# A change to a kernel

A Trainium2 kernel in raw Bass. Each change is traced through the code before it is run; then its result is given, and at the end why.

## The inputs

From the reference program:

~~~python
kernel_name = 'mk_prb_d2_jaxref_r4_de5c35'
~~~

The reference program's inputs, by name, type and shape:

~~~text
L0_attn_x: float32 [8, 512, 256]
L0_attn_Wq: float32 [256, 1024]
L0_attn_Wk: float32 [256, 1024]
L0_attn_Wv: float32 [256, 1024]
L0_attn_Wproj: float32 [1024, 256]
L0_attn_q_rms_w: float32 [64]
L0_attn_k_rms_w: float32 [64]
L0_attn_omega: float32 [16]
L0_attn_u: float32 [16, 64]
L0_ffn_gate_w: float32 [32, 256]
L0_ffn_gate_b: float32 [32]
L0_ffn_w1: float32 [32, 257, 1024]
L0_ffn_w2: float32 [32, 1025, 256]
L1_attn_W_K: float32 [256, 256]
L1_attn_W_V: float32 [256, 256]
L1_attn_W1: float32 [64, 256]
L1_attn_W2: float32 [256, 64]
L1_attn_m1: float32 [64, 256]
L1_attn_m2: float32 [256, 64]
L1_ffn_router_w: float32 [16, 256]
L1_ffn_router_b: float32 [16]
L1_ffn_w1: float32 [1024, 256]
L1_ffn_b1: float32 [1024]
L1_ffn_w2: float32 [256, 1024]
L1_ffn_b2: float32 [256]
~~~

## The kernel

This version passes the check below. Parts that the changes do not touch are left out, as marked.

~~~python
import math
from collections import namedtuple
from contextlib import ExitStack
import concourse.bass as bass
import concourse.mybir as mybir
F32 = mybir.dt.float32
F32R = mybir.dt.float32r
U32 = mybir.dt.uint32
ALU = mybir.AluOpType
ACT = mybir.ActivationFunctionType
AX = mybir.AxisListType
P = 128
# ... lines 13 to 15 left out
class Signal:
    def __init__(self, ctx, nc, name, per, unit=1):
        self.per, self.unit = per, unit
        self.sem = ctx.enter_context(nc.semaphore(name))
    def at(self, turn, n=None):
        n = self.per if n is None else n
        return max(turn * (self.per * self.unit) + n * self.unit, 0)
# ... lines 23 to 25 left out
        self.sem = ctx.enter_context(nc.semaphore(name))
# ... lines 27 to 30 left out
def share(nc, ctx, name, *sets):
    out, most = [], 0
    for tiles in sets:
# ... lines 34 to 36 left out
    ctx.enter_context(nc.sbuf_tensor(name, [P, most], F32))
# ... lines 38 to 41 left out
def build(nc, t, out):
    x_in = t["L0_attn_x"]
    B, T, C = x_in.shape
    NT = T // P
# ... lines 46 to 49 left out
    F = t["L0_ffn_w1"].shape[2]
# ... lines 51 to 55 left out
    GRP = P // E
# ... lines 57 to 63 left out
    with ExitStack() as whole:
        def sb_in(ctx):
            return lambda name, shape, dt=F32: ctx.enter_context(nc.sbuf_tensor(name, shape, dt))
        def banks(ctx, n, name):
            return [ctx.enter_context(nc.psum_tensor(f"{name}{i}", [P, 512], F32)) for i in range(n)]
        sb = sb_in(whole)
        ident = sb("ident", [P, P])
        merged = sb("merged", [P, KC, E, B])
        half = sb("half", [P, 16])
        carrier = whole.enter_context(nc.semaphore("carrier"))
        with ExitStack() as ctx, nc.Block() as block:
            s_zero = ctx.enter_context(nc.semaphore("s_zero"))
            @block.gpsimd
            def _(eng):
                eng.memset(ident[:, :], 0.0).then_inc(s_zero, 1)
                eng.memset(half[:, :], -0.5)
                eng.wait_ge(s_zero, 1)
                eng.affine_select(out=ident[:, :], in_=ident[:, :], compare_op=ALU.not_equal, fill=1.0,
                                  base=0, pattern=[[-1, P]], channel_multiplier=1)
        g = dict(nc=nc, B=B, T=T, C=C, NT=NT, KC=KC, H=H, D=D, HP=HP, E=E, F=F, NB=NB, HC=HC, M1=M1, TOPK=TOPK, GRP=GRP,
                 sb_in=sb_in, banks=banks, ident=ident, merged=merged, half=half, carrier=carrier,
# ... lines 85 to 91 left out
    KC, HP, NT, T, C, H, D = (g[k] for k in ("KC", "HP", "NT", "T", "C", "H", "D"))
# ... lines 93 to 133 left out
def route_tokens(nc, t, g):
    B, T, C, NT, KC, E, H, D = (g[k] for k in ("B", "T", "C", "NT", "KC", "E", "H", "D"))
    ident, merged, half = g["ident"], g["merged"], g["half"]
# ... lines 137 to 142 left out
    with ExitStack() as ctx:
# ... lines 144 to 200 left out
        with nc.Block() as block:
            @block.sync
            def _(eng):
                def get(b):
                    eng.dma_start(x[b % SLOTS][:, :, :], t["L0_attn_x"][b].rearrange("(n p) c -> p n c", p=P)).then_inc(load[b % SLOTS].sem, 16)
                get(0)
                eng.dma_start(gate_in[:, :], t["L0_ffn_gate_w"]).then_inc(gate_load.sem, 16)
                eng.dma_start(gate_b[:, :], t["L0_ffn_gate_b"].unsqueeze(1)).then_inc(gate_load.sem, 16)
                get(1)
                get(2)
# ... lines 211 to 218 left out
                for b in range(B):
                    put(b)
                    if b + 3 < B:
                        eng.wait_ge(xn_done.sem, xn_done.at(b))
                        get(b + 3)
# ... lines 224 to 230 left out
            def _(eng):
                eng.wait_ge(gate_load.sem, gate_load.at(0))
                for k in range(KC):
                    m = eng.transpose(bP[:, k * E:(k + 1) * E], gate_in[:, k * P:(k + 1) * P], ident[0:E, 0:E])
                m.then_inc(gate_t.sem, 1)
                def turn_x(b):
                    eng.wait_ge(lo_done.sem, lo_done.at(b - 2))
                    eng.wait_ge(xn_done.sem, xn_done.at(b))
                    for k in range(KC):
                        for n in range(NT):
                            m = eng.transpose(bT[b % 2][k][:, n * P:(n + 1) * P], xn[b % SLOTS][:, n, k * P:(k + 1) * P], ident[:, :])
                        m.then_inc(pe_xT.sem, 1)
                def gate(b):
# ... lines 244 to 247 left out
                    for k in range(KC):
                        eng.wait_ge(lo_done.sem, lo_done.at(b, k + 1))
                        for w, a in ((gT_hi, x_lo), (gT_lo, x_hi), (gT_hi, x_hi)):
                            m = eng.matmul(bL[0:E, :], w[:, k, :], a[:, k, :], start=start,
                                           stop=(k == KC - 1 and w is gT_hi and a is x_hi))
                            start = False
                    m.then_inc(pe_gate.sem, 1)
                def turn_pick(b):
                    eng.wait_ge(pick_done.sem, pick_done.at(b))
                    eng.wait_ge(pickT_done.sem, pickT_done.at(b - 1))
                    for n in range(NT):
                        m = eng.transpose(bP[:, n * E:(n + 1) * E], pick[:, b % 2, n * P:(n + 1) * P], ident[0:E, 0:E])
# ... lines 260 to 353 left out
            def _(eng):
                def power(b):
# ... lines 356 to 358 left out
                    eng.tensor_tensor(rstd[:, u, :], var[:, u, :], half[:, 0:NT], ALU.pow).then_inc(rstd_done.sem, 1)
# ... lines 360 to 390 left out
                for b in range(B):
# ... lines 392 to 395 left out
                    if b == 2:
                        eng.wait_ge(u_max.sem, u_max.at(0))
                        eng.tensor_tensor(ss[:, :], ss[:, :], half[:, 0:H], ALU.pow).then_inc(u_rs.sem, 1)
# ... lines 399 to 500 left out
def attend(nc, t, out, g):
    B, T, C, NT, KC, H, D, HP, E, F, GRP = (g[k] for k in (
        "B", "T", "C", "NT", "KC", "H", "D", "HP", "E", "F", "GRP"))
    merged, eo_d = g["merged"], g["eo_d"]
    FW = F // GRP
    NF = FW // P
    NTURN = B * HP
# ... lines 508 to 510 left out
    ident = g["ident"]
# ... lines 512 to 519 left out
    with ExitStack() as ctx:
# ... lines 521 to 532 left out
        shift32 = sb("shift32", [P, NT, 2])
        qT = sb("qT", [P, T])
        kT = sb("kT", [P, T])
        scores, hidden = share(
            nc, ctx, "area_p",
            tuple((f"prob{u}{h}", [P, off[NT]], F32) for u in range(2) for h in range(2)) + (
                ("probT0", [P, off[NT]], F32), ("probT1", [P, off[NT]], F32), ("v", [P, 3, NT, P], F32)),
            (("hT_hi", [P, HC, T], F32R), ("hT_lo", [P, HC, T], F32R), ("mem", [M1 + 1, T], F32)))
        prob = [[scores[f"prob{u}{h}"] for h in range(2)] for u in range(2)]
        probT = [scores[f"probT{h}"] for h in range(2)]
        v = scores["v"]
        low = sb("low", [P, 2 * NT])
        den = sb("dens", [P, 2 * NT])
        rec = sb("rec", [P, 2 * NT])
        area_y = sb("area_y", [P, HP * T])
        yT = area_y[:, :].rearrange("p (h n) -> p h n", h=HP)
        xr = sb("xr", [P, NT, C])
        lnv = sb("lnv", [P, NT * 4])
        r0 = sb("r0", [P, NT * 4])
        nw = sb("nw", [P, NT * 4])
        area_w1 = sb("area_w1", [P, KC * F])
        w1 = area_w1[:, :].rearrange("p (k f) -> p k f", k=KC)
        bias1 = sb("bias1", [P, FW])
        area_w2 = sb("area_w2", [P, GRP * NF * C])
        w2 = area_w2[:, :].rearrange("p (j c) -> p j c", j=GRP * NF)
        hid = sb("hid", [P, 2, FW])
        hidT = sb("hidT", [P, NF, P])
        eo = sb("eo", [P, C])
# ... lines 561 to 570 stand in the diff
        w1_load, w2_load, eo_store = ev("w1_load", 1, 16), ev("w2_load", 1, 16), ev("eo_store", 1, 16)
        bias1_load, bias2_load, biased = ev("bias1_load", GRP, 16), ev("bias2_load", 1, 16), ev("biased", 1)
        pe_q, pe_t, pe_s, pe_y, pe_o = ev("pe_q", NT), ev("pe_t", 3), ev("pe_s", 8), ev("pe_y", 1), ev("pe_o", 4)
        pe_p0, pe_p1 = ev("pe_p0", 3), ev("pe_p1", 3)
        pe_h, pe_hT, pe_eo = ev("pe_h", 1), ev("pe_hT", 1), ev("pe_eo", 1)
        raw_A, squared, r0_done, gate_exp = ev("raw_A", NT - 1), ev("squared", 1), ev("r0_done", 2), ev("gate_exp", 2)
        kT_done, kaug_done, exp_done = ev("kT_done", 1), ev("kaug_done", 1), ev("p_exp", 8)
        pt0_A, pt1_A, y_done, hid_done = ev("pt0_A", 2), ev("pt1_A", 2), ev("y_done", 1), ev("hid_done", 1)
        raw_D, ssd, newton, norm_done = ev("raw_D", 1), ev("ssd", 2), ev("newton", 3), ev("norm_done", 1)
        gate_in, gate_g, qT_done, maxed = ev("gate_in", 2), ev("gate_g", 1), ev("qT_done", 1), ev("maxed", 8)
        rec_done, p_done, pt0_D, pt1_D = ev("rec_done", 2), ev("p_done", 2), ev("pt0_D", 1), ev("pt1_D", 1)
        o_done, hidT_done, eo_done = ev("o_done", 4), ev("hidT_done", 1), ev("eo_done", 1)
        aug_done, v_done = ev("aug_done", 6), ev("v_done", 1)
        tok_done = ev("tok_done", 1)
        pe_prep = ev("pe_prep", 1)
        prep_hi, prep_done, spread_set, prepared = ev("prep_hi", 1), ev("prep_done", 1), ev("spread_set", 4), ev("prepared", 1)
        def begins_in(s):
            return 2 * (s // 4) + s % 4 if s < NTURN and s % 4 < 2 else None
        def ends_in(s):
            return 2 * (s // 4) + s % 4 - 2 if s < NTURN and s % 4 >= 2 else None
        l2 = g["l2_weights"]
        up_hi, up_lo, downT_hi, downT_lo = (l2[k] for k in ("up_hi", "up_lo", "downT_hi", "downT_lo"))
        readT_hi, readT_lo, spread, shutT = (l2[k] for k in ("readT_hi", "readT_lo", "spread", "shutT"))
        sp, m1T, rT, number = (l2[k] for k in ("sp", "m1T", "rT", "number"))
        jobs = [((m1T[:, :, :],), M1, [m1n[:, k * P:(k + 1) * P] for k in range(KC)]),
                ((rT[:, :, :],), NB, [rn[:, k * P:(k + 1) * P] for k in range(KC)]),
                ((backT[0:M1, :],), P, [m2n[:, k, :] for k in range(KC)])]
        for k in range(KC):
# ... lines 599 to 606 left out
        def filled(n):
            dst, width, srcs = jobs[n]
            rows, cols = dst[0].shape[0], width * len(srcs or (0,) * KC)
            view = bQ[n % 2][0:rows, 0:cols]
            return view.rearrange("p (a b) -> p a b", b=dst[0].shape[2]) if len(dst[0].shape) == 3 else view
        jobs_at = {(NTURN - 2, 0): (0, 1), (NTURN - 2, 1): (2, 3), (NTURN - 2, 2): (4,), (NTURN - 2, 3): (5,),
                   (NTURN - 1, 0): (6,), (NTURN - 1, 1): (7,), (NTURN - 1, 2): (8,), (NTURN - 1, 3): (9,),
                   (NTURN, 0): (10,), (NTURN, 1): (11,)}
        second = second_layer(nc, t, out, dict(
            g, ctx=ctx, up_hi=up_hi, up_lo=up_lo, downT_hi=downT_hi, downT_lo=downT_lo, readT_hi=readT_hi, readT_lo=readT_lo,
            spread=spread, shutT=shutT, rT=rT, number=number, area_raw=area_raw, area_sq=area_sq, hidden=hidden,
            area_y=area_y, area_w1=area_w1, area_w2=area_w2, bF=bS[0:2], bR=bS[2], bU=bQ, bD=bR[0:2], bMem=bR[2],
            x1_stored=xr_store, prepared=prepared))
        with nc.Block() as block:
            @block.sync
            def _(eng):
# ... lines 623 to 626 left out
                def load_w1(m):
# ... lines 628 to 630 left out
                    for j in range(GRP):
                        eng.dma_start(bias1[j * E:(j + 1) * E, :], t["L0_ffn_w1"][m, C, j * FW:(j + 1) * FW].partition_broadcast(E)).then_inc(
                            bias1_load.sem, 16)
                def load_w2(m):
                    eng.wait_ge(pe_eo.sem, pe_eo.at(m - 1))
# ... lines 636 to 656 left out
                for s in range(NTURN + 1):
                    b = s // HP
                    if begins_in(s) is not None and begins_in(s) + 1 < E:
# ... lines 660 to 671 left out
                    if ends_in(s) is not None:
                        store_eo(ends_in(s))
                        if ends_in(s) + 1 < E:
                            load_w2(ends_in(s) + 1)
# ... lines 676 to 687 left out
            def _(eng):
                def project(j, n):
                    if n == 0:
                        eng.wait_ge(xT_load[(j // HP) % 2].sem, xT_load[(j // HP) % 2].at(j // HP // 2 - 1))
                        eng.wait_ge(raw_A.sem, raw_A.at(j - 1, 2))
                    elif n == 1:
                        eng.wait_ge(raw_A.sem, raw_A.at(j - 1, 3))
                    elif n == 2:
                        eng.wait_ge(raw_D.sem, raw_D.at(j))
                    else:
                        eng.wait_ge(raw_A.sem, raw_A.at(j, 1))
                    start = True
                    for k in range(KC):
                        for a, w in ((xT_lo, w_hi), (xT_hi, w_lo), (xT_hi, w_hi)):
                            m = eng.matmul(bQ[n % 2][:, 0:W], a[:, (j // HP) % 2, k, n * P:(n + 1) * P], w[:, k, j % HP, :],
                                           start=start, stop=(k == KC - 1 and a is xT_hi and w is w_hi))
                            start = False
                    m.then_inc(pe_q.sem, 1)
                def scores(c):
                    for h in range(2):
                        i, at = place[c, h]
                        rows = slice(h * D, (h + 1) * D)
                        eng.matmul(bS[i][:, at:at + (c + 1) * P], qT[rows, c * P:(c + 1) * P], kT[rows, 0:(c + 1) * P],
                                   start=True, stop=False)
                    for h in range(2):
                        i, at = place[c, h]
                        rows = slice(h * D, (h + 1) * D)
                        m = eng.matmul(bS[i][:, at:at + (c + 1) * P], qaug[rows, c * P:(c + 1) * P],
                                       kaug[rows, 0:(c + 1) * P], start=False, stop=True)
# ... lines 717 to 733 stand in the diff
                    for n in range(NT):
                        m = eng.transpose(bR[0][:, n * P:(n + 1) * P], qkn[:, n, 0:P], ident[:, :])
                    m.then_inc(pe_t.sem, 1)
                def turn_k(j):
                    for n in range(NT):
                        m = eng.transpose(bR[1][:, n * P:(n + 1) * P], qkn[:, n, P:2 * P], ident[:, :])
                    m.then_inc(pe_t.sem, 1)
                def turn_aug(j):
                    eng.wait_ge(aug_done.sem, aug_done.at(j))
                    eng.wait_ge(y_done.sem, y_done.at(j - 2))
                    for n in range(NT):
                        m = eng.transpose(bR[2][0:AG, n * P:(n + 1) * P], ag[:, n, :].bitcast(F32), ident[:, :])
                    m.then_inc(pe_t.sem, 1)
                def turn_p(s, h, i):
                    chunks, pe_p = ((0,), (1,), (2, 3))[i], (pe_p0, pe_p1)[h]
                    at = 0
                    for kc in chunks:
                        for c in range(kc, NT):
                            m = eng.transpose(bR[i][:, at:at + P],
                                              prob[s % 2][h][:, off[c] + kc * P:off[c] + (kc + 1) * P], ident[:, :])
                            at += P
                    m.then_inc(pe_p.sem, 1)
                def turn_p0(s):
                    eng.wait_ge(p_done.sem, p_done.at(s, 1))
                    for i in range(3):
                        turn_p(s, 0, i)
                def turn_p1(s):
                    eng.wait_ge(p_done.sem, p_done.at(s, 2))
                    eng.wait_ge(pt0_A.sem, pt0_A.at(s, 1))
                    turn_p(s, 1, 0)
                    eng.wait_ge(pt0_D.sem, pt0_D.at(s))
                    turn_p(s, 1, 1)
                    eng.wait_ge(pt0_A.sem, pt0_A.at(s, 2))
                    turn_p(s, 1, 2)
                def values(s):
                    eng.wait_ge(v_done.sem, v_done.at(s))
                    eng.wait_ge(pt1_D.sem, pt1_D.at(s))
                    eng.wait_ge(pt1_A.sem, pt1_A.at(s))
                    for kc in range(NT):
                        for h in range(2):
                            m = eng.matmul(bY[h * D:(h + 1) * D, kc * P:T], v[:, s % 3, kc, h * D:(h + 1) * D],
                                           probT[h][:, offT[kc]:offT[kc + 1]], start=(kc == 0), stop=(kc == NT - 1))
                    m.then_inc(pe_y.sem, 1)
                def hidden(m, s):
                    eng.wait_ge(maxed.sem, maxed.at(s, 4))
                    eng.wait_ge(tok_done.sem, tok_done.at(m))
                    eng.wait_ge(w1_load.sem, w1_load.at(m))
                    for k in range(KC):
                        for j in range(GRP):
                            p = eng.matmul(bX[j * E:(j + 1) * E, 0:FW], tok[:, k, :], w1[:, k, j * FW:(j + 1) * FW],
# ... lines 784 to 795 stand in the diff
                        for j in range(GRP):
                            p = eng.matmul(bX[j * E:(j + 1) * E, 0:C], hidT[:, f, j * E:(j + 1) * E],
                                           w2[:, j * NF + f, :], start=(f == 0), stop=(f == NF - 1))
                    p.then_inc(pe_eo.sem, 1)
                def output(b, n):
                    if n == 0:
                        eng.wait_ge(y_done.sem, y_done.at(b * HP + HP - 1))
                    if n >= 2:
                        eng.wait_ge(o_done.sem, o_done.at(b, n - 1))
                    elif b < B - 1:
                        eng.wait_ge(raw_A.sem, raw_A.at(b * HP + HP + 2, n + 2))
                    else:
                        eng.wait_ge(prep_done.sem, prep_done.at(len(jobs) - 1))
                    for h in range(HP):
                        m = eng.matmul(bQ[n % 2][:, 0:C], yT[:, h, n * P:(n + 1) * P], w_proj[:, h, :],
                                       start=(h == 0), stop=(h == HP - 1))
                    m.then_inc(pe_o.sem, 1)
                def prepare(s, slot):
                    for n in jobs_at.get((s, slot), ()):
                        dst, width, srcs = jobs[n]
                        if n == 0:
                            eng.wait_ge(g["l1_load"], 9 * 16)
                            eng.wait_ge(raw_A.sem, raw_A.at(NTURN - 1))
                        eng.wait_ge(prep_done.sem, prep_done.at(n - 2))
                        if srcs is None:
                            for k in range(KC):
                                for kk in range(KC):
                                    m = eng.matmul(bQ[n % 2][:, k * M1:(k + 1) * M1], wk[:, kk, k * P:(k + 1) * P],
                                                   m1T[:, kk, :], start=(kk == 0), stop=(kk == KC - 1))
                        else:
                            for i, src in enumerate(srcs):
                                rows, cols = src.shape
                                m = eng.transpose(bQ[n % 2][0:cols, i * width:(i + 1) * width], src, ident[0:rows, 0:rows])
                        m.then_inc(pe_prep.sem, 1)
                for j in range(2):
                    for n in range(NT):
                        project(j, n)
                turn_q(0)
                turn_k(0)
                turn_aug(0)
                for s in range(NTURN + 1):
                    if s < NTURN:
                        eng.wait_ge(qT_done.sem, qT_done.at(s))
                        eng.wait_ge(kT_done.sem, kT_done.at(s))
                        eng.wait_ge(kaug_done.sem, kaug_done.at(s))
                        scores_3(s)
                    else:
                        eng.wait_ge(y_done.sem, y_done.at(s - 2))
                    if s > 0:
                        turn_p0(s - 1)
                    if s + 2 < NTURN:
# ... lines 847 to 867 stand in the diff
                    if s + 1 < NTURN:
# ... lines 869 to 876 stand in the diff
                    if 0 < s < NTURN and s % HP == 0:
                        for n in range(NT):
                            output(s // HP - 1, n)
                second.tensor(eng, lambda n: output(B - 1, n))
            @block.scalar
            def _(eng):
                eng.preload_act_table_set("natural_log_exp_and_others")
                def take_raw(j, n):
                    eng.wait_ge(pe_q.sem, pe_q.at(j, n + 1))
                    if n == 1:
                        eng.wait_ge(v_done.sem, v_done.at(j - 2))
                        eng.wait_ge(norm_done.sem, norm_done.at(j - 2))
                        eng.wait_ge(gate_in.sem, gate_in.at(j - 2))
                    eng.activation(raw[:, j % 2, n, :], bQ[n % 2][:, 0:W], ACT.Copy).then_inc(raw_A.sem, 1)
                def square(j):
                    eng.wait_ge(raw_A.sem, raw_A.at(j))
                    eng.wait_ge(raw_D.sem, raw_D.at(j))
                    eng.wait_ge(ssd.sem, ssd.at(j - 1, 1))
                    eng.activation(sq[:, :, :], raw[:, j % 2, :, 0:2 * P], ACT.Square).then_inc(squared.sem, 1)
                def rsqrt(j):
                    eng.wait_ge(ssd.sem, ssd.at(j))
                    eng.activation(lnv[:, :], ss[:, :], ACT.Ln).then_inc(r0_done.sem, 1)
                    eng.wait_ge(newton.sem, newton.at(j - 1))
                    eng.wait_ge(r0_done.sem, r0_done.at(j, 1))
                    eng.activation(r0[:, :], lnv[:, :], ACT.Exp, scale=-0.5).then_inc(r0_done.sem, 1)
                def gate(j):
                    eng.wait_ge(gate_in.sem, gate_in.at(j))
                    eng.wait_ge(gate_g.sem, gate_g.at(j - 1))
# ... lines 905 to 907 left out
                def copy_k(j):
                    eng.wait_ge(pe_s.sem, pe_s.at(j - 1))
# ... lines 910 to 914 left out
                def exps(s, c):
                    if c == NT - 1:
                        eng.wait_ge(rec_done.sem, rec_done.at(s - 1))
                    for h in range(2):
                        i = order.index((c, h))
                        eng.wait_ge(maxed.sem, maxed.at(s, i + 1))
                        sl = prob[s % 2][h][:, off[c]:off[c + 1]]
                        eng.activation(sl, sl, ACT.Exp, scale=-1.0, bias=low[:, i:i + 1],
                                       accum_out=den[:, i:i + 1]).then_inc(exp_done.sem, 1)
                def copy_p(s, h, i):
                    pe_p, done = (pe_p0, pe_p1)[h], (pt0_A, pt1_A)[h]
                    if h == 0 and i == 0:
                        eng.wait_ge(pe_y.sem, pe_y.at(s - 1))
                    eng.wait_ge(pe_p.sem, pe_p.at(s, i + 1))
                    x, y = segT[i]
                    eng.activation(probT[h][:, x:y], bR[i][:, 0:y - x], ACT.Copy).then_inc(done.sem, 1)
                def copy_y(s):
                    eng.wait_ge(pe_o.sem, pe_o.at(s // HP - 1))
                    eng.wait_ge(pe_y.sem, pe_y.at(s))
                    eng.activation(yT[:, s % HP, :], bY[:, :], ACT.Copy).then_inc(y_done.sem, 1)
                def gelu(pair):
                    eng.wait_ge(biased.sem, biased.at(2 * pair + 1))
                    eng.activation(hid[:, :, :], hid[:, :, :], ACT.Gelu).then_inc(hid_done.sem, 1)
                    eng.preload_act_table_set("natural_log_exp_and_others")
                def prepare(s, slot):
                    for n in jobs_at.get((s, slot), ()):
                        if n in wide:
                            eng.wait_ge(pe_prep.sem, pe_prep.at(n))
                            eng.activation(jobs[n][0][0], filled(n), ACT.Copy).then_inc(prep_hi.sem, 1)
                for j in range(2):
                    for n in range(1, NT):
                        take_raw(j, n)
                    if j == 0:
                        square(0)
                        rsqrt(0)
                        gate(0)
                copy_k(0)
                copy_aug(0)
# ... lines 953 to 985 stand in the diff
                        copy_k(s + 1)
                        copy_aug(s + 1)
                    if s + 2 < NTURN:
                        take_raw(s + 2, 3)
                    prepare(s, 3)
                second.scalar(eng)
            @block.vector
            def _(eng):
                def take_raw(j):
                    eng.wait_ge(pe_q.sem, pe_q.at(j, 1))
                    eng.wait_ge(v_done.sem, v_done.at(j - 2))
                    eng.wait_ge(squared.sem, squared.at(j - 2))
                    eng.tensor_copy(raw[:, j % 2, 0, :], bQ[0][:, 0:W]).then_inc(raw_D.sem, 1)
                def mean_square(j):
                    eng.wait_ge(squared.sem, squared.at(j))
                    eng.tensor_reduce(ss[:, :], sq[:, :, :].rearrange("p n (i d) -> p (n i) d", d=D), AX.X,
                                      ALU.add).then_inc(ssd.sem, 1)
                    eng.wait_ge(ssd.sem, ssd.at(j, 1))
                    eng.tensor_scalar(ss[:, :], ss[:, :], 1.0 / D, EPS, ALU.mult, ALU.add).then_inc(ssd.sem, 1)
                def newton_step(j):
                    eng.wait_ge(r0_done.sem, r0_done.at(j))
                    eng.scalar_tensor_tensor(nw[:, :], r0[:, :], -0.5, r0[:, :], ALU.mult, ALU.mult).then_inc(newton.sem, 1)
                    eng.wait_ge(newton.sem, newton.at(j, 1))
                    eng.tensor_tensor(nw[:, :], nw[:, :], ss[:, :], ALU.mult).then_inc(newton.sem, 1)
                    eng.wait_ge(newton.sem, newton.at(j, 2))
                    eng.scalar_tensor_tensor(rs[:, :, :].rearrange("p n i -> p (n i)"), nw[:, :], 1.5,
                                             r0[:, :], ALU.add, ALU.mult).then_inc(newton.sem, 1)
                def gate_input(j):
                    eng.wait_ge(newton.sem, newton.at(j))
                    eng.wait_ge(raw_A.sem, raw_A.at(j))
                    eng.wait_ge(gate_exp.sem, gate_exp.at(j - 1))
                    eng.wait_ge(aug_done.sem, aug_done.at(j - 1, 1))
                    eng.tensor_tensor(gl[:, :, :], raw[:, j % 2, :, 3 * P:W], rs[:, :, 2:4], ALU.mult).then_inc(gate_in.sem, 1)
                    eng.wait_ge(gate_in.sem, gate_in.at(j, 1))
                    eng.scalar_tensor_tensor(ge[:, :, :], gl[:, :, :], -1.0, gl[:, :, :], ALU.mult, ALU.min).then_inc(gate_in.sem, 1)
                def gate(j):
                    eng.wait_ge(gate_exp.sem, gate_exp.at(j))
                    eng.scalar_tensor_tensor(gl[:, :, :], gl[:, :, :], 0.0, gp[:, :, :], ALU.max, ALU.add).then_inc(gate_g.sem, 1)
                def norm(j):
                    eng.wait_ge(pe_t.sem, pe_t.at(j - 1, 2))
                    eng.tensor_tensor(
                        qkn[:, :, :].rearrange("p n (i d) -> p n i d", d=D),
                        raw[:, j % 2, :, 0:2 * P].rearrange("p n (i d) -> p n i d", d=D),
                        rs[:, :, :].unsqueeze(3).to_broadcast([P, NT, 4, D]), ALU.mult).then_inc(norm_done.sem, 1)
                def copy_q(j):
                    eng.wait_ge(pe_s.sem, pe_s.at(j - 1))
                    eng.wait_ge(pe_t.sem, pe_t.at(j, 1))
                    eng.tensor_scalar(qT[:, :], bR[0][:, :], q_scale[:, 0:1], None, ALU.mult).then_inc(qT_done.sem, 1)
                def lows(s, c):
                    if c == NT - 1:
                        eng.wait_ge(pe_p1.sem, pe_p1.at(s - 2))
                        eng.wait_ge(exp_done.sem, exp_done.at(s - 1))
# ... lines 1038 to 1044 stand in the diff
                            accum_out=low[:, k:k + 1]).then_inc(maxed.sem, 1)
                def divide(s, half):
                    eng.wait_ge(exp_done.sem, exp_done.at(s, 4 * half + 4))
# ... lines 1048 to 1054 stand in the diff
                        if half == 1:
                            p.then_inc(p_done.sem, 1)
                def copy_p(s, h):
                    pe_p, done = (pe_p0, pe_p1)[h], (pt0_D, pt1_D)[h]
                    if h == 0:
                        eng.wait_ge(pe_y.sem, pe_y.at(s - 1))
# ... lines 1061 to 1070 stand in the diff
                    eng.wait_ge(pe_hT.sem, pe_hT.at(m - 2))
                    eng.tensor_tensor(hid[:, m % 2, :], bX[:, 0:FW], bias1[:, :], ALU.add).then_inc(biased.sem, 1)
# ... lines 1073 to 1079 stand in the diff
                    eng.wait_ge(bias2_load.sem, bias2_load.at(m))
                    eng.tensor_tensor(eo[:, :], bX[:, 0:C], bias2[:, :], ALU.add).then_inc(eo_done.sem, 1)
                def output(b, n):
                    eng.wait_ge(xr_load.sem, xr_load.at(b))
                    eng.wait_ge(pe_o.sem, pe_o.at(b, n + 1))
                    eng.tensor_tensor(xr[:, n, :], bQ[n % 2][:, 0:C], xr[:, n, :], ALU.add).then_inc(o_done.sem, 1)
                def prepare(s, slot):
                    for n in jobs_at.get((s, slot), ()):
                        dst = jobs[n][0]
                        eng.wait_ge(pe_prep.sem, pe_prep.at(n))
                        if n in wide:
                            eng.wait_ge(prep_hi.sem, prep_hi.at(wide.index(n)))
                            eng.tensor_tensor(dst[1], filled(n), dst[0].bitcast(F32), ALU.subtract).then_inc(prep_done.sem, 1)
                        else:
                            eng.tensor_copy(dst[0], filled(n)).then_inc(prep_done.sem, 1)
                    if (s, slot) == (NTURN, 1):
                        eng.wait_ge(prep_done.sem, prep_done.at(len(jobs) - 1))
                        for part in (readT_hi, readT_lo):
                            eng.tensor_scalar(part[:, :, M1:P], up_lo[:, :, 0, M1:P].bitcast(F32), 0.0, None, ALU.mult)
                        eng.wait_ge(spread_set.sem, spread_set.at(0))
                        eng.tensor_copy(spread[:, :, :], sp[:, :, :]).then_inc(prepared.sem, 1)
                take_raw(0)
                mean_square(0)
                newton_step(0)
                gate_input(0)
                norm(0)
                gate(0)
                take_raw(1)
                copy_q(0)
                for s in range(NTURN + 1):
                    if s < NTURN:
                        lows(s, 3)
                    if s > 0:
                        copy_p(s - 1, 0)
                    if s + 2 < NTURN:
                        take_raw(s + 2)
# ... lines 1116 to 1125 stand in the diff
                        norm(s + 1)
                        gate(s + 1)
# ... lines 1128 to 1140 stand in the diff
                    if s < NTURN:
                        divide(s, 1)
                    if ends_in(s) is not None:
                        copy_expert_output(ends_in(s))
                    prepare(s, 3)
                    if 0 < s < NTURN and s % HP == 0:
                        for n in range(NT):
                            output(s // HP - 1, n)
                second.vector(eng, lambda n: output(B - 1, n))
            @block.gpsimd
            def _(eng):
                def augment(j):
                    hp = j % HP
                    eng.wait_ge(gate_g.sem, gate_g.at(j))
                    eng.wait_ge(pe_t.sem, pe_t.at(j - 1, 3))
                    eng.tensor_tensor(slope32[:, :, :], gl[:, :, :],
                                      omega[:, hp * 2:hp * 2 + 2].unsqueeze(1).to_broadcast([P, NT, 2]),
                                      ALU.mult).then_inc(aug_done.sem, 1)
                    eng.wait_ge(aug_done.sem, aug_done.at(j, 1))
                    eng.tensor_tensor(shift32[:, :, :], slope32[:, :, :],
                                      pos[:, :].unsqueeze(2).to_broadcast([P, NT, 2]), ALU.mult).then_inc(aug_done.sem, 1)
                    eng.tensor_copy(ag[:, :, 0:AG:D], slope32[:, :, :]).then_inc(aug_done.sem, 1)
                    eng.wait_ge(aug_done.sem, aug_done.at(j, 3))
                    eng.tensor_tensor(ag[:, :, 1:AG:D], slope32[:, :, :], ag[:, :, 0:AG:D].bitcast(F32),
                                      ALU.subtract).then_inc(aug_done.sem, 1)
                    eng.tensor_copy(ag[:, :, 2:AG:D], shift32[:, :, :]).then_inc(aug_done.sem, 1)
                    eng.wait_ge(aug_done.sem, aug_done.at(j, 5))
                    eng.tensor_tensor(ag[:, :, 3:AG:D], shift32[:, :, :], ag[:, :, 2:AG:D].bitcast(F32),
                                      ALU.subtract).then_inc(aug_done.sem, 1)
                def take_v(j):
                    eng.wait_ge(raw_A.sem, raw_A.at(j))
                    eng.wait_ge(raw_D.sem, raw_D.at(j))
# ... lines 1173 to 1179 left out
                for s in range(NTURN):
                    if begins_in(s) is not None:
# ... lines 1182 to 1198 left out
def second_layer(nc, t, out, g):
    B, T, C, NT, KC, E, NB, HC, M1, TOPK, GRP, F = (g[k] for k in (
        "B", "T", "C", "NT", "KC", "E", "NB", "HC", "M1", "TOPK", "GRP", "F"))
    ident, half, pick_d, x1_d, eo_d, ctx = (g[k] for k in ("ident", "half", "pick_d", "x1_d", "eo_d", "ctx"))
# ... lines 1203 to 1222 left out
    at = 0
# ... lines 1224 to 1271 left out
    def tensor(eng, output):
# ... lines 1273 to 1281 left out
        def turn_x(b):
            eng.wait_ge(xn_done.sem, xn_done.at(b))
            eng.wait_ge(x1_done.sem, x1_done.at(b))
            for k in range(KC):
                for n in range(NT):
                    m = eng.transpose(bF[k][:, n * P:(n + 1) * P], xn[:, n, k * P:(k + 1) * P], ident[:, :])
# ... lines 1288 to 1296 left out
        def turn_shut(b):
            eng.wait_ge(shut_done.sem, shut_done.at(b))
            for n in range(NT):
                m = eng.transpose(bF[0][0:NB, n * P:(n + 1) * P], shut[:, n, :], ident[:, :])
            m.then_inc(pe_shut.sem, pe_shut.unit)
        def product(b, bank, hi, lo, first, done):
            start = first
            for k in range(KC):
                for w, x in ((lo, xT_hi), (hi, xT_lo), (hi, xT_hi)):
                    m = eng.matmul(bank[:, :], w[:, k, :], x[:, b % 2, k, :], start=start,
                                   stop=(k == KC - 1 and w is hi and x is xT_hi))
# ... lines 1308 to 1314 left out
        def up(b, hs):
            for h in hs:
                if h == 0:
                    eng.wait_ge(relu_done.sem, relu_done.at(b - 1, HC - 1))
                elif h == 1:
# ... lines 1320 to 1324 left out
        def down(b, ns):
            for n in ns:
# ... lines 1327 to 1333 left out
                for h in range(HC):
# ... lines 1335 to 1337 left out
                    for part, w in ((hT_lo, downT_hi), (hT_hi, downT_lo), (hT_hi, downT_hi)):
                        m = eng.matmul(o, part[:, h, n * P:(n + 1) * P], w[:, h, :], start=False,
                                       stop=(h == HC - 1 and part is hT_hi and w is downT_hi))
# ... lines 1341 to 1401 left out
    def gpsimd(eng):
        eng.memset(mem[M1:M1 + 1, :], 1.0).then_inc(mem_one.sem, mem_one.unit)
        eng.wait_ge(mem_one.sem, mem_one.at(0))
        for b in range(0, B):
            eng.wait_ge(var_done.sem, var_done.at(b))
            eng.wait_ge(xn_done.sem, xn_done.at(b - 1))
            eng.tensor_tensor(rstd[:, :], var[:, :], half[:, 0:NT], ALU.pow).then_inc(rstd_done.sem, rstd_done.unit)
# ... lines 1409 to 1521 left out
~~~

## The check

Each version is built for the chip and then run in the instruction-level simulator with its race detector on. The run must end, and the outputs must be finite and agree with the reference within bounds. A version can fail by a data race, a semaphore race, a deadlock, NaN or inf, wrong values, a read of memory that it has not written, or a refusal by the build. The simulator fills memory that was never written with NaN and refuses most reads of bytes that still belong to an earlier tile.

## Change 1, to the kernel above

~~~diff
--- before.py
+++ after.py
@@ -561,10 +561,10 @@
         bank = g["banks"](ctx, 8, "at")
         bQ, bR, bS = bank[0:2], bank[2:5], bank[5:8]
         bY = bR[2]
-        bX = bS[0]
-        order = [(c, h) for c in reversed(range(NT)) for h in range(2)]
-        place = {(3, 0): (0, 0), (3, 1): (1, 0), (2, 0): (2, 0), (2, 1): (0, 0),
-                 (1, 0): (1, 0), (1, 1): (2, 0), (0, 0): (1, 2 * P), (0, 1): (2, 2 * P)}
+        bX = bS[2]
+        order = [(c, h) for c in (3, 1, 2, 0) for h in range(2)]
+        place = {(3, 0): (0, 0), (3, 1): (1, 0), (1, 0): (2, 0), (1, 1): (2, 2 * P),
+                 (2, 0): (1, 0), (2, 1): (0, 0), (0, 0): (1, 3 * P), (0, 1): (0, 3 * P)}
         ev = lambda name, per, unit=1: Signal(ctx, nc, name, per, unit)
         xr_load, xr_store = ev("xr_load", 1, 16), ev("xr_store", 1, 16)
         xT_load = [ev(f"xT_load{u}", 2, 16) for u in range(2)]
@@ -717,17 +717,17 @@
                         m.then_inc(pe_s.sem, 1)
                 def scores_3(s):
                     eng.wait_ge(maxed.sem, maxed.at(s - 1))
+                    scores(3)
+                def scores_210(s):
                     if begins_in(s - 1) is not None:
                         eng.wait_ge(biased.sem, biased.at(begins_in(s - 1)))
                     if s > 1 and ends_in(s - 1) is not None:
                         eng.wait_ge(eo_done.sem, eo_done.at(ends_in(s - 1)))
-                    scores(3)
-                def scores_2(s):
-                    eng.wait_ge(maxed.sem, maxed.at(s, 1))
+                    scores(1)
+                    eng.wait_ge(maxed.sem, maxed.at(s, 2))
+                    if ends_in(s) is not None:
+                        eng.wait_ge(hidT_done.sem, hidT_done.at(ends_in(s)))
                     scores(2)
-                def scores_10(s):
-                    eng.wait_ge(maxed.sem, maxed.at(s, 3))
-                    scores(1)
                     scores(0)
                 def turn_q(j):
                     eng.wait_ge(norm_done.sem, norm_done.at(j))
@@ -784,12 +784,13 @@
                                            start=(k == 0), stop=(k == KC - 1))
                     p.then_inc(pe_h.sem, 1)
                 def turn_hidden(m, s):
-                    eng.wait_ge(maxed.sem, maxed.at(s, 4))
+                    eng.wait_ge(maxed.sem, maxed.at(s, 1))
                     eng.wait_ge(hid_done.sem, hid_done.at(m // 2))
                     for f in range(NF):
-                        p = eng.transpose(bX[:, f * P:(f + 1) * P], hid[:, m % 2, f * P:(f + 1) * P], ident[:, :])
+                        p = eng.transpose(bS[0][:, f * P:(f + 1) * P], hid[:, m % 2, f * P:(f + 1) * P], ident[:, :])
                     p.then_inc(pe_hT.sem, 1)
-                def expert_output(m):
+                def expert_output(m, s):
+                    eng.wait_ge(maxed.sem, maxed.at(s, 4))
                     eng.wait_ge(hidT_done.sem, hidT_done.at(m))
                     eng.wait_ge(w2_load.sem, w2_load.at(m))
                     for f in range(NF):
@@ -847,21 +848,21 @@
                         eng.wait_ge(o_done.sem, o_done.at((s - 1) // HP - 1))
                         project(s + 2, 0)
                     prepare(s, 0)
-                    if s < NTURN:
-                        scores_2(s)
                     if s > 0:
                         turn_p1(s - 1)
+                    if ends_in(s) is not None:
+                        turn_hidden(ends_in(s), s)
                     if s + 2 < NTURN:
                         project(s + 2, 1)
                     prepare(s, 1)
                     if s < NTURN:
-                        scores_10(s)
+                        scores_210(s)
+                    if s > 0:
+                        values(s - 1)
                     if begins_in(s) is not None:
                         hidden(begins_in(s), s)
                     if ends_in(s) is not None:
-                        turn_hidden(ends_in(s), s)
-                    if s > 0:
-                        values(s - 1)
+                        expert_output(ends_in(s), s)
                     if s + 2 < NTURN:
                         project(s + 2, 2)
                     prepare(s, 2)
@@ -869,8 +870,6 @@
                         turn_q(s + 1)
                         turn_k(s + 1)
                         turn_aug(s + 1)
-                    if ends_in(s) is not None:
-                        expert_output(ends_in(s))
                     if s + 2 < NTURN:
                         project(s + 2, 3)
                     prepare(s, 3)
@@ -953,33 +952,33 @@
                 for s in range(NTURN + 1):
                     if s + 1 < NTURN:
                         square(s + 1)
-                    if s % 4 == 2:
-                        gelu(s // 4)
                     if s > 0:
                         copy_p(s - 1, 0, 0)
                         copy_p(s - 1, 0, 2)
+                    if s % 4 == 2:
+                        gelu(s // 4)
+                    elif s < NTURN:
+                        exps(s, 3)
                     prepare(s, 0)
-                    if s < NTURN:
-                        exps(s, 3)
-                    if s + 1 < NTURN:
-                        rsqrt(s + 1)
-                    if s < NTURN:
-                        exps(s, 2)
                     if s > 0:
                         copy_p(s - 1, 1, 0)
                         copy_p(s - 1, 1, 2)
+                    if s + 1 < NTURN:
+                        rsqrt(s + 1)
+                    if s % 4 == 2:
+                        exps(s, 3)
                     prepare(s, 1)
+                    if s + 2 < NTURN:
+                        take_raw(s + 2, 1)
                     if s + 1 < NTURN:
                         gate(s + 1)
-                    if s + 2 < NTURN:
-                        take_raw(s + 2, 1)
                     if s < NTURN:
                         exps(s, 1)
+                        exps(s, 2)
+                        exps(s, 0)
                     if s > 0:
                         copy_y(s - 1)
                     prepare(s, 2)
-                    if s < NTURN:
-                        exps(s, 0)
                     if s + 2 < NTURN:
                         take_raw(s + 2, 2)
                     if s + 1 < NTURN:
@@ -1038,7 +1037,7 @@
                     for h in range(2):
                         i, at = place[c, h]
                         k = order.index((c, h))
-                        eng.wait_ge(pe_s.sem, pe_s.at(s, 8 if c < 2 else k + 1))
+                        eng.wait_ge(pe_s.sem, pe_s.at(s, {3: k + 1, 1: 4, 2: 8, 0: 8}[c]))
                         eng.tensor_tensor_reduce(
                             out=prob[s % 2][h][:, off[c]:off[c + 1]], in0=bS[i][:, at:at + (c + 1) * P],
                             in1=mask[:, (NT - 1 - c) * P:T], scale=-1.0, scalar=-LOWEST, op0=ALU.add, op1=ALU.min,
@@ -1048,7 +1047,7 @@
                     eng.reciprocal(rec[:, 4 * half:4 * half + 4], den[:, 4 * half:4 * half + 4]).then_inc(rec_done.sem, 1)
                     eng.wait_ge(rec_done.sem, rec_done.at(s, half + 1))
                     for h in range(2):
-                        for c in ((3, 2), (1, 0))[half]:
+                        for c in ((3, 1), (2, 0))[half]:
                             k = order.index((c, h))
                             sl = prob[s % 2][h][:, off[c]:off[c + 1]]
                             p = eng.tensor_scalar(sl, sl, rec[:, k:k + 1], None, ALU.mult)
@@ -1061,10 +1060,6 @@
                     eng.wait_ge(pe_p.sem, pe_p.at(s, 2))
                     x, y = segT[1]
                     eng.tensor_copy(probT[h][:, x:y], bR[1][:, 0:y - x]).then_inc(done.sem, 1)
-                def copy_hidden(m):
-                    eng.wait_ge(pe_hT.sem, pe_hT.at(m))
-                    eng.wait_ge(pe_eo.sem, pe_eo.at(m - 1))
-                    eng.tensor_copy(hidT[:, :, :], bQ[1][:, 0:FW].rearrange("p (f q) -> p f q", f=NF)).then_inc(hidT_done.sem, 1)
                 def add_bias(m):
                     eng.wait_ge(bias1_load.sem, bias1_load.at(m))
                     eng.wait_ge(pe_h.sem, pe_h.at(m))
@@ -1073,7 +1068,7 @@
                 def copy_hidden(m):
                     eng.wait_ge(pe_hT.sem, pe_hT.at(m))
                     eng.wait_ge(pe_eo.sem, pe_eo.at(m - 1))
-                    eng.tensor_copy(hidT[:, :, :], bX[:, 0:FW].rearrange("p (f q) -> p f q", f=NF)).then_inc(hidT_done.sem, 1)
+                    eng.tensor_copy(hidT[:, :, :], bS[0][:, 0:FW].rearrange("p (f q) -> p f q", f=NF)).then_inc(hidT_done.sem, 1)
                 def copy_expert_output(m):
                     eng.wait_ge(pe_eo.sem, pe_eo.at(m))
                     eng.wait_ge(eo_store.sem, eo_store.at(m - 1))
@@ -1116,10 +1111,10 @@
                     if s + 1 < NTURN:
                         mean_square(s + 1)
                     prepare(s, 0)
-                    if s < NTURN:
-                        lows(s, 2)
                     if s > 0:
                         copy_p(s - 1, 1)
+                    if ends_in(s) is not None:
+                        copy_hidden(ends_in(s))
                     if s + 1 < NTURN:
                         newton_step(s + 1)
                         gate_input(s + 1)
@@ -1128,13 +1123,12 @@
                     prepare(s, 1)
                     if s < NTURN:
                         lows(s, 1)
+                        lows(s, 2)
                         lows(s, 0)
+                    if s < NTURN:
+                        divide(s, 0)
                     if begins_in(s) is not None:
                         add_bias(begins_in(s))
-                    if ends_in(s) is not None:
-                        copy_hidden(ends_in(s))
-                    if s < NTURN:
-                        divide(s, 0)
                     prepare(s, 2)
                     if s + 1 < NTURN:
                         copy_q(s + 1)
~~~

### Trace

1. Diff in order.
- Hunk 561: `bX` moves from `bS[0]` to `bS[2]`. `order` becomes c = 3, 1, 2, 0. `place` is rewritten.
- Hunk 717: the `biased`/`eo_done` waits move from `scores_3` into `scores_210`, which issues chunks 1, 2, 0 with `maxed` and `hidT_done` waits.
- Hunk 784: `turn_hidden` writes `bS[0]` after `maxed` 1. `expert_output` gains `s` and a wait for `maxed` 4.
- Hunks 847 and 869: the PE order becomes turn_p1, turn_hidden, project 1, scores_210, values, hidden, expert_output.
- Hunk 953: the ACT order changes for gelu, exps, rsqrt, take_raw and copy_p.
- Hunk 1038: the `pe_s` thresholds in `lows` become k+1, 4, 8, 8.
- Hunk 1048: `divide` halves become (3,1) and (2,0).
- Hunks 1061 and 1073: the duplicate `copy_hidden` goes, and the remaining one reads `bS[0]`.
- Hunks 1116 and 1128: the DVE order changes.

2. Extents of the new places, 512 fp32 columns to a bank. (3,0) takes bS0 0:512 and (3,1) takes bS1 0:512. (1,0) takes bS2 0:256 and (1,1) takes bS2 256:512. (2,0) takes bS1 0:384 and (2,1) takes bS0 0:384. (0,0) takes bS1 384:512 and (0,1) takes bS0 384:512. Nothing overflows a bank, and tiles live together have disjoint columns.

3. Do the written-bits survive? `scores(c)` first runs both heads with `start=True, stop=False`, then both heads with `qaug`/`kaug` and `start=False, stop=True`. For c = 3 the heads are in bS0 and bS1, so each start clears only its own bank. For c = 2 they are in bS1 and bS0. For c = 0 they are again in bS1 and bS0; the chunk 2 groups there are already stopped, and cleared bits leave their data alone.

4. For c = 1, by hand:
- matmul A, (1,0): start, bS2 0:256 receives q·k, bits 0:256 set.
- matmul B, (1,1): start, bS2 256:512.
- matmul C, (1,0): `start=False` on 0:256.
- matmul D, (1,1): `start=False` on 256:512.

Both outputs span all 128 partitions, so they share every quadrant. The Trainium skill's page "PSUM — Partial Sum Buffer" says a first matmul clears the bits of the whole 2 KiB bank over the quadrants it writes, and that a later non-first matmul overwrites where the bit is clear. B therefore clears the bits of 0:256, and C overwrites q·k with the augmentation term alone. D finds its bits set and adds correctly. Before the change (1,0) was in bS1 and (1,1) in bS2, so the interleaving was harmless.

5. Is the loss repaired or masked? `lows` reads `bS[2][:, 0:256]` after `pe_s` reaches 4 and adds only the mask. Nothing writes q·k again. Token chunk 1 of head 0 in every pair would get a softmax over the positional/gate term only. The values are finite: they are bounded by the row extreme `low` and exponentiated as before. The probabilities feed `divide`, `turn_p`, `values`, the projection and the output, for every turn s.

6. Could a race be met first? `lows(s,3)` for head 0 waits for `pe_s` 1 and reads bS0 while PE writes only bS1. `scores(1)` writes bS2; its former contents come from `hidden` or `expert_output` of s-1, closed by `biased` or `eo_done`. `turn_hidden` writes bS0 after `maxed` 1, when (3,0) has been read. As far as that wait alone shows, DVE may then be reading bS1, another bank. `scores(2)` writes bS1 and bS0 after `maxed` 2, and `hidT_done` closes the bS0 transpose. On DVE, `lows(s,2)` waits for 8, so PE has finished both chunks in bS0 and bS1. `hidden` and `expert_output` write bS2 only after `maxed` 4, which both (1,h) reads have reached.

7. bR banks: `values` writes bR2 after the `pt1_A` and `pt1_D` waits, which cover the head 1 copies. `turn_q(s+1)` and `turn_k(s+1)` follow `values` on PE, so the same waits cover bR0 and bR1. `turn_aug` waits for `y_done` of s-1 before it touches bR2.

8. Could the new order deadlock? Take s = 2. PE: `turn_p0(1)`, then `turn_p1(1)`, which needs `pt0_A` and `pt0_D`; ACT supplies the former before gelu and DVE the latter early. `turn_hidden(0,2)` needs `hid_done` 1. gelu(0) needs `biased` 2, made by DVE in s = 0 and 1. DVE then runs `copy_p(1,1)` and `copy_hidden(0)`. `newton_step(3)` needs `r0_done`, made by ACT's rsqrt after its head 1 copies, whose PE transposes precede `turn_hidden`. `scores_210(2)` needs `maxed` 2, already made by `lows(2,3)`, and `hidT_done`. No cycle.

9. Take s = 1. ACT runs `exps(1,3)` before the head 1 copies, and it needs `lows(1,3)` plus `rec_done` of s = 0, both early on DVE. `take_raw(3,1)` now precedes `gate(2)` and needs PE's `project(3,1)`, which is before `scores_210`. DVE's `gate(2)` waits for ACT's gate, and that chain does not need any later DVE step. `divide(1,0)` needs `exp_done` 4, from chunks 3 and 1, the first two on ACT. Then `copy_y(0)` needs `values(0)`, which follows `scores_210(1)`.

10. Last turn: at s = NTURN the score, exps and hidden paths are skipped. `turn_p1` waits for `p_done` 2, made by `divide(NTURN-1,1)`. `copy_y` follows `values`. The final expert output read of bS2 precedes the second layer's DVE work on that queue; PE's `turn_x` there waits for `xn_done` and `x1_done`. The first use of `bR` in the second layer is in lines left out.

11. Counts and indices: `low`, `den` and `rec` columns follow `order`. Half 0 of `rec` covers k = 0..3, which is chunks 3 and 1, matching the (3,1) tuple; half 1 matches (2,0). The removed `copy_hidden` was overridden by the later definition, so its loss changes nothing. All new operands are PSUM on PE and DVE, which is legal.

12. Weighing: the ordering steps show no race or cycle, and the finding of step 4 happens on every schedule and every turn. By the written-bits, the results should be finite, with head 0 of chunk 1 missing its q·k term. The residual doubt is whether the tolerance hides it, which is unlikely with a quarter of the rows in half the heads affected. Wrong values are forecast.

Verdict before the run: it gives wrong values (chance of passing: 4 in 100).

### Result

The version failed with a data race.

~~~text
PsumBankConflict: PSUM bank conflict (core 0): PE WRITE(at7) and the earlier PE WRITE(at7) both use PSUM bank 7, partitions 0-31, and nothing orders them: the earlier instruction is PE instruction #287 and engine PE is only synchronized with PE instructions through #270. PSUM collision: two Tensor Engine matmuls from different row tiles (stationary operands at SBUF partitions 0 and 64, tiling mode 64x128) write the same PSUM bank quadrant (partitions 0-127 and 0-127) without ordering. The PE array runs different row tiles of one tiling mode concurrently; on trn2 this is NRT error 1004 (PSUM_COLLISION) at 4 or more fp32 columns per matmul and silently wrong sums at 1-2 columns.
Prior Instruction I-1763 :  PE Matmult out=[dt.float32@at7_set:[[512, 128], [1, 256]]] in=[dt.float32@kT_set:[[512, 64], [1, 256]], dt.float32@qT_set+128:[[512, 64], [1, 128]]] start_tensor_calc=True stop_tensor_calc=False tile_size=(64, 128) tile_position=(0, 0) 
Current Instruction I-1764 :  PE Matmult out=[dt.float32@at7_set+256:[[512, 128], [1, 256]]] in=[dt.float32@kT_set+32768:[[512, 64], [1, 256]], dt.float32@qT_set+32896:[[512, 64], [1, 128]]] start_tensor_calc=True stop_tensor_calc=False tile_size=(64, 128) tile_position=(64, 0) 
~~~

## Trying a fix

Two unordered PE writes meet in `at7`, which is `bS[2]`: columns 0:256 from row tile 0 and 256:512 from row tile 64. They are the two `start=True` matmuls of `scores(1)`, because `rows` starts at 0 for head 0 and 64 for head 1. The changed `place` entries for (1, 0) and (1, 1) set this off; every other chunk has its heads in separate banks. Step 4 saw the same pair but only its cleared bits. The repair tried here closes head 0, with its augmentation term, before head 1 starts. `pe_s` supplies that: chunk 3 makes counts 1 and 2, head 0 of chunk 1 makes 3. Moving a head would bring back waits on the chunk 3 banks. Chunks 2 and 0 need nothing: in `bS[1]` both are head 0, in `bS[0]` both head 1.

~~~diff
--- before.py
+++ after.py
@@ -704,11 +704,11 @@
                             start = False
                     m.then_inc(pe_q.sem, 1)
-                def scores(c):
-                    for h in range(2):
+                def scores(c, heads=(0, 1)):
+                    for h in heads:
                         i, at = place[c, h]
                         rows = slice(h * D, (h + 1) * D)
                         eng.matmul(bS[i][:, at:at + (c + 1) * P], qT[rows, c * P:(c + 1) * P], kT[rows, 0:(c + 1) * P],
                                    start=True, stop=False)
-                    for h in range(2):
+                    for h in heads:
                         i, at = place[c, h]
                         rows = slice(h * D, (h + 1) * D)
@@ -724,5 +724,7 @@
                     if s > 1 and ends_in(s - 1) is not None:
                         eng.wait_ge(eo_done.sem, eo_done.at(ends_in(s - 1)))
-                    scores(1)
+                    scores(1, (0,))
+                    eng.wait_ge(pe_s.sem, pe_s.at(s, 3))
+                    scores(1, (1,))
                     eng.wait_ge(maxed.sem, maxed.at(s, 2))
                     if ends_in(s) is not None:
~~~

Head 0 issues its start and its stop, then PE waits for count 3, so the row tiles no longer overlap. Head 1's start clears only bits of a finished group, so the wrong values of step 4 go too. The total stays at eight increments per turn, and the wait needs only earlier PE work, so it adds no cycle. What remains is a second fault in the reordered queues or in the left-out second layer, which inherits the moved `bX`. Chance of passing: 85 in 100.

The patched version passed the check.

The run confirms that the order around `eng.wait_ge(pe_s.sem, pe_s.at(s, 3))` suffices; the patched version was not run on a chip. The patch cures the fault and gives up the overlap of chunk 1's two row tiles. "Moving a head would bring back waits on the chunk 3 banks" is too broad: `bQ[0]` lies outside them, and would need its own waits around `take_raw` and `project`. "Which inherits the moved `bX`" is loose: `bX` itself is not passed on, and the second layer gets `bS[2]`, the bank that `bX` now names, as its `bR`. Most of that layer's code is left out, so only the passing run speaks for it.

## Why change 1 failed

The deciding rule is in the Trainium skill's page "PSUM — Partial Sum Buffer": different row tiles may not write one bank and quadrant at the same time, whatever the columns, and software must order them. The page measured error 1004 at 4 or more columns; these matmuls have 256, so a chip would be harmed too. Before the change, chunk 1 used `bS[1]` and `bS[2]`, and a `maxed` wait stood between (3, 0) and (2, 1) in `bS[0]`.

The trace in hindsight. The forecast of wrong values missed the first failure. Step 4 had the exact pair, "matmul A, (1,0)" and "matmul B, (1,1)", sharing every quadrant of one bank, but took the two writes as executing in turn and followed only the written-bits. Step 6, asking about races, checked PE writes against DVE reads and against the banks' earlier contents, and never compared the two PE writes inside `scores(1)` with each other. Step 12's claim that the ordering steps show "no race or cycle" is therefore false as to the race, and the "disjoint columns" of step 2 were no protection.

The second fault named in step 4, B's start clearing the bits of columns 0 to 255 before C, follows from the PSUM page but no run showed it: the check stopped earlier.

To carry over. When a change moves matmul outputs to new PSUM banks, list the operands' start partitions for every pair of TensorE writes into one bank and quadrant: different row tiles of one tiling mode need separate banks or quadrants, or a wait or an explicit drain between them, even with disjoint columns.
